# A change to a kernel

A Trainium2 kernel in raw Bass for eight cores. Each change is traced through the code before it is run; then its result is given, and at the end why.

## The inputs

From the reference program:

~~~python
kernel_name = 'mk_seq_preln_d1_jaxref_1024_773b11'
def setup_inputs(seed: int = 0):
    np.random.seed(seed)
    _w = jnp.asarray
    def _L0_attn_setup():
        import jax, jax.numpy as jnp
        import numpy as np
        key = jax.random.key(seed)
        ks = jax.random.split(key, 5)
        B, T, D = (4, 4096, 1024)
        x = jax.random.normal(ks[0], (B, T, D), dtype=jnp.float32)
        Wqkv = jax.random.normal(ks[1], (D, 3 * D), dtype=jnp.float32) * D ** (-0.5)
        bqkv = jax.random.normal(ks[2], (3 * D,), dtype=jnp.float32) * 0.02
        Wout = jax.random.normal(ks[3], (D, D), dtype=jnp.float32) * D ** (-0.5)
        bout = jax.random.normal(ks[4], (D,), dtype=jnp.float32) * 0.02
        return {'x': x, 'Wqkv': Wqkv, 'bqkv': bqkv, 'Wout': Wout, 'bout': bout}
    _L0_attn_in = _L0_attn_setup()
    def _L0_ffn_setup():
        import jax, jax.numpy as jnp
        import numpy as np
        LN_EPS = 1e-05
        def layer_norm(x, g, b):
            mu = jnp.mean(x, axis=-1, keepdims=True)
            var = jnp.mean(jnp.square(x - mu), axis=-1, keepdims=True)
            return (x - mu) * jax.lax.rsqrt(var + LN_EPS) * g + b
        def ternary_quant(w):
            scale = 1.0 / jnp.clip(jnp.mean(jnp.abs(w)), 1e-05)
            wq = jnp.clip(jnp.round(w * scale), -1.0, 1.0) / scale
            return w + jax.lax.stop_gradient(wq - w)
        key = jax.random.key(seed)
        ks = jax.random.split(key, 3)
        dim, hidden = (1024, 4096)
        B, S = (8, 1024)
        x = jax.random.normal(ks[0], (B, S, dim), dtype=jnp.float32)
        w1 = jax.random.normal(ks[1], (hidden, dim), dtype=jnp.float32) * 0.02
        w2 = jax.random.normal(ks[2], (dim, hidden), dtype=jnp.float32) * 0.02
        return {'x': x, 'ln1_g': jnp.ones((dim,), jnp.float32), 'ln1_b': jnp.zeros((dim,), jnp.float32), 'w1': w1, 'b1': jnp.zeros((hidden,), jnp.float32), 'ln2_g': jnp.ones((hidden,), jnp.float32), 'ln2_b': jnp.zeros((hidden,), jnp.float32), 'w2': w2, 'b2': jnp.zeros((dim,), jnp.float32)}
    _L0_ffn_in = _L0_ffn_setup()
    _d = {
        "L0_attn_x": _L0_attn_in["x"],
        "L0_attn_Wqkv": _L0_attn_in["Wqkv"],
        "L0_attn_bqkv": _L0_attn_in["bqkv"],
        "L0_attn_Wout": _L0_attn_in["Wout"],
        "L0_attn_bout": _L0_attn_in["bout"],
        "L0_ffn_ln1_g": _L0_ffn_in["ln1_g"],
        "L0_ffn_ln1_b": _L0_ffn_in["ln1_b"],
        "L0_ffn_w1": _L0_ffn_in["w1"],
        "L0_ffn_b1": _L0_ffn_in["b1"],
        "L0_ffn_ln2_g": _L0_ffn_in["ln2_g"],
        "L0_ffn_ln2_b": _L0_ffn_in["ln2_b"],
        "L0_ffn_w2": _L0_ffn_in["w2"],
        "L0_ffn_b2": _L0_ffn_in["b2"],
    }
    _x0 = _d["L0_attn_x"]
    _d["L0_attn_x"] = jax.random.normal(jax.random.fold_in(jax.random.key(seed), 1), (8, 4096, 1024), dtype=_x0.dtype)
    del _x0
    return _d
~~~

## The kernel

This version passes the check below. Parts that the changes do not touch are left out, as marked.

~~~python
import numpy as np
import ml_dtypes
from contextlib import ExitStack
import concourse.bass as bass
import concourse.mybir as mybir
from concourse.bass_utils import run_bass_kernel_spmd
F32 = mybir.dt.float32
BF16 = mybir.dt.bfloat16
FP8 = mybir.dt.float8e4
I8 = mybir.dt.int8
AF = mybir.ActivationFunctionType
ALU = mybir.AluOpType
AX = mybir.AxisListType
D = 1024
H = 4096
E3 = 3 * D
EPS = 1e-5
C_BQ = 0
C_G1 = 8
C_B1L = 16
C_B1F = 24
C_G2 = 56
C_B2L = 88
N_COLS = 120
NQ1 = 20
NK = 4
class Sem:
    def __init__(self, nc, es, name):
        self.h = es.enter_context(nc.semaphore(name))
        self.name = name
        self.n = 0
    def inc(self, inst, k=1):
        inst.then_inc(self.h, k)
        self.n += k
        return inst
def build_program(T):
    NT = T // 128
    NG = NT // 4
    nc = bass.Bass("TRN2", target_bir_lowering=False)
    x_d = nc.dram_tensor("x", [T, D], F32, kind="ExternalInput").ap()
    wqkv_d = nc.dram_tensor("wqkv", [D, E3], F32, kind="ExternalInput").ap()
    wout_d = nc.dram_tensor("wout", [D, D], F32, kind="ExternalInput").ap()
    w1t_d = nc.dram_tensor("w1t", [D, H], F32, kind="ExternalInput").ap()
    w2t_d = nc.dram_tensor("w2t", [H, D], F32, kind="ExternalInput").ap()
    cols_d = nc.dram_tensor("cols", [128, N_COLS], F32, kind="ExternalInput").ap()
    bkv_d = nc.dram_tensor("bkv", [1, 2 * D], F32, kind="ExternalInput").ap()
    bout_d = nc.dram_tensor("bout", [1, D], F32, kind="ExternalInput").ap()
    b2_d = nc.dram_tensor("b2", [1, D], F32, kind="ExternalInput").ap()
    out_d = nc.dram_tensor("out", [T, D], F32, kind="ExternalOutput").ap()
    x2_d = nc.dram_tensor("x2scr", [T, D], F32, kind="Internal").ap()
    zs_d = nc.dram_tensor("zscr", [4 * 128, 8 * 512], BF16, kind="Internal").ap()
# ... lines 52 to 57 left out
    def sb(name, shape, dtype):
        return es.enter_context(nc.sbuf_tensor(name, shape, dtype))
    with nc.sbuf_tensor("z1T", [128, 8 * T], BF16) as z1T:
# ... lines 61 to 70 left out
    cols = sb("cols_sb", [128, N_COLS], F32)
# ... lines 72 to 75 left out
    kvc = sb("kvc", [128, 16], F32)
# ... lines 77 to 81 left out
    def sbA(name, shape, dtype):
        return esA.enter_context(nc.sbuf_tensor(name, shape, dtype))
# ... lines 84 to 87 left out
    with nc.sbuf_tensor("kb4", [128, 4 * D], F32) as kb4:
# ... lines 89 to 93 left out
    with nc.sbuf_tensor("brow", [1, 2 * D], F32) as brow:
# ... lines 95 to 102 left out
    def sbB(name, shape, dtype):
        return esB.enter_context(nc.sbuf_tensor(name, shape, dtype))
    w1q = sbB("w1q", [128, 8 * H], FP8)
    w2q = sbB("w2q", [128, 32 * D], FP8)
    sbB("pad_wq", [128, 8 * D], BF16)
    wout = sbB("wout_sb", [128, 8 * D], BF16)
    sbB("pad_xr", [128, 4 * D], F32)
    wst2 = sbB("wst2", [128, 3 * 512], F32)
# ... lines 111 to 118 left out
    def sbC(name, shape, dtype):
        return esC.enter_context(nc.sbuf_tensor(name, shape, dtype))
# ... lines 121 to 136 left out
    tps = p1.enter_context(nc.psum_tensor("tps", [128, D], BF16))
    mis = p1.enter_context(nc.psum_tensor("mis", [128, 512], F32))
    kvps = [p1.enter_context(nc.psum_tensor(f"kvps{i}", [128, D], F32)) for i in range(3)]
    p1.close()
    p2 = ExitStack()
    q0ps = p2.enter_context(nc.psum_tensor("q0ps", [128, 512], F32))
    p2.enter_context(nc.psum_tensor("pad_mis2", [128, 512], F32))
    q1ps = p2.enter_context(nc.psum_tensor("q1ps", [128, 512], F32))
    zps = p2.enter_context(nc.psum_tensor("zps", [128, 1024], BF16))
    patt = [p2.enter_context(nc.psum_tensor(f"patt{i}", [128, D], F32)) for i in range(2)]
# ... lines 147 to 149 left out
    y1p0 = p3.enter_context(nc.psum_tensor("y1p0", [128, 512], F32))
    p3.enter_context(nc.psum_tensor("pad_mis3", [128, 512], F32))
    y1p1 = p3.enter_context(nc.psum_tensor("y1p1", [128, 512], F32))
    y2x = p3.enter_context(nc.psum_tensor("y2x", [128, 512], F32))
    y2p = [p3.enter_context(nc.psum_tensor(f"y2p{i}", [128, D], F32)) for i in range(2)]
    p3.close()
    y1p = [y1p0, y1p1]
    def S(name):
        return Sem(nc, es, name)
    xl = [S(f"xl{i}") for i in range(4)]
    wl = [S(f"wl{i}") for i in range(4)]
    w2l = [S(f"w2l{i}") for i in range(3)]
    x2s = [S(f"x2s{i}") for i in range(4)]
    x2l = [S(f"x2l{i}") for i in range(4)]
    ost = [S(f"ost{i}") for i in range(4)]
    kwl = [S(f"kwl{i}") for i in range(8)]
    vwl = [S(f"vwl{i}") for i in range(8)]
    wql = S("wql"); wol = [S(f"wol{i}") for i in range(2)]
    idl = S("idl"); coll = S("coll"); bkl = S("bkl"); bkm = S("bkm"); bkd = S("bkd"); boutl = S("boutl")
    b2l = S("b2l"); sell = S("sell")
    cini = S("cini"); gbd = S("gbd")
    bnd = S("bnd"); lsd = S("lsd"); h1d = S("h1d"); tpd = S("tpd"); hev = S("hev")
    kvm = S("kvm"); kve = S("kve"); knd = S("knd"); pd = S("pd"); acd = S("acd")
    wca = S("wca"); mrd = S("mrd"); mmm = S("mmm"); msc = S("msc"); q1d = S("q1d")
    kvf = S("kvf"); kvr = S("kvr")
    qmm = S("qmm"); qrd = S("qrd"); nad = S("nad"); qnm = S("qnm"); qns = S("qns")
    atm = S("atm"); xbd = S("xbd"); x2d = S("x2d"); rsd = S("rsd"); r2d = S("r2d"); z1d = S("z1d"); zpm = S("zpm")
    zev = S("zev"); q2d = S("q2d")
    y1d = S("y1d"); gld = S("gld"); sqd = S("sqd"); aqd = S("aqd"); h4d = S("h4d"); asd = S("asd")
    smm = S("smm"); vr2 = S("vr2"); sd2 = S("sd2"); y2d = S("y2d"); od = S("od")
    zst = [S(f"zst{i}") for i in range(4)]
    zld = [S(f"zld{i}") for i in range(4)]
    td = S("td"); ssd = S("ssd"); y2r = S("y2r")
    xb2 = S("xb2"); csm = S("csm"); rwd = S("rwd"); bcm = S("bcm"); cbd = S("cbd")
    wseq = [("m1", i) for i in range(32)] + [("m2", i) for i in range(18)]
    for i in range(14):
        wseq.append(("q1", i))
        wseq.append(("m2", 18 + i))
    wseq += [("q1", i) for i in range(14, NQ1)]
    NW = len(wseq)
# ... lines 190 to 197 left out
    STEP_M2 = wstep[m2_last] + 1
    assert wstep[q1_first] >= STEP_M1 + 3 and STEP_M2 + 1 < NT
    N1H = 2 * (32 - NQ1)
    NH = N1H + 2 * 32
    halves = [list(range(3 * t, min(3 * t + 3, NH))) for t in range(NT)]
    assert 3 * (NT - 2) >= NH
    def w1_src(i):
        c, qd = i // 4, i % 4
        return w1t_d[c * 128:(c + 1) * 128, qd * 1024:(qd + 1) * 1024]
    def w2_src(r):
        return w2t_d[r * 128:(r + 1) * 128, :]
    def w1_dst(i):
        c, qd = i // 4, i % 4
        return w1q[:, c * H + qd * 1024:c * H + (qd + 1) * 1024]
    def wslot(s):
        return wst[:, s * 1024:(s + 1) * 1024]
    def w2slot(h):
        return wst2[:, (h % 3) * 512:(h % 3 + 1) * 512]
    def half_src(h):
        if h < N1H:
            i, hh = NQ1 + h // 2, h % 2
            return w1_src(i)[:, hh * 512:(hh + 1) * 512]
        r, hh = (h - N1H) // 2, h % 2
        return w2_src(r)[:, hh * 512:(hh + 1) * 512]
    def half_dst(h):
        if h < N1H:
            i, hh = NQ1 + h // 2, h % 2
            return w1_dst(i)[:, hh * 512:(hh + 1) * 512]
        k = h - N1H
        return w2blk(k // 2, k % 2)
    def xslot(n):
        return xr[:, (n % 4) * D:(n % 4 + 1) * D]
    def x2slot(t):
        return x2r[:, (t % 4) * D:(t % 4 + 1) * D]
    def rows(dram, t):
        return dram[t * 128:(t + 1) * 128, :]
    def qblock(s, e, i):
        r, k = (e // 2, i) if s % 2 == 0 else (i, e // 2)
        o = r * 1024 + (e % 2) * 512 + k * 128
        return qT[:, o:o + 128]
    def qchunk(s, e):
        q4 = qT[:, :].rearrange("p (r k) -> p r k", r=4)
        if s % 2 == 0:
            return q4[:, e // 2, (e % 2) * 512:(e % 2 + 1) * 512]
        o = (e % 2) * 512 + (e // 2) * 128
        return q4[:, :, o:o + 128]
    def qpsum(s, e):
        if s == 0 and 2 <= e < 6:
            return patt[(e - 2) // 2][:, (e % 2) * 512:(e % 2 + 1) * 512]
        return qps[e % 2][:, :]
# ... lines 248 to 250 left out
    def kbuf(j):
        return kb4[:, j * D:(j + 1) * D] if j < NK else kb[:, :]
    def zslot(g):
        return g if g < 4 else 2 + g % 2
    def zgroup(slot):
        return z1T[:, slot * 4096:(slot + 1) * 4096]
    def ztile(n):
        zg = zgroup(n // 4).rearrange("p (c t) -> p c t", c=8)
        return zg[:, :, (n % 4) * 128:(n % 4 + 1) * 128]
    def zblock(n, c):
        o = (n // 4) * 4096 + c * 512 + (n % 4) * 128
        return z1T[:, o:o + 128]
    def zmoving(slot, c):
        return z1T[:, slot * 4096 + c * 512:slot * 4096 + (c + 1) * 512]
    def w2blk(r, hh):
        o = hh * 16384 + r * 512
        return w2q[:, o:o + 512]
    def hq(j, i):
        return h4T[:, :].rearrange("p (r t) -> p r t", r=32)[
            :, 16 * j:16 * j + 16, 256 * i:256 * i + 256]
    def s3d(st):
        return st[:, :].rearrange("p (r t) -> p r t", r=16)
    def left(p, r, u):
        o = u * 128
        if p in (1, 2):
            o += ((p - 1) * 16 + r) * 512
            return h4T[:, o:o + 128]
        if p in (4, 7):
            o += 256 + ((16 if p == 4 else 0) + r) * 512
            return h4T[:, o:o + 128]
        st = {3: s4t, 5: s1t, 6: s2t}[p]
        return st[:, r * 256 + o:r * 256 + o + 128]
    def right(p, r):
        if p == 1:
            return w2blk(r, 0)
        if p == 2:
            return w2blk(16 + r, 0)
        if p == 3:
            return w2blk(16 + r, 1)
        tw = {4: t4w, 5: t1w, 6: t2w, 7: t3w}[p]
        return tw[:, r * 512:(r + 1) * 512]
    def pbank(p, u):
        if p in (1, 6, 7):
            return y2p[0][:, u * 512:(u + 1) * 512]
        if p in (2, 5, 3):
            return y2p[1][:, u * 512:(u + 1) * 512]
        return y1p1[:, :] if u else y2x[:, :]
# ... lines 298 to 302 left out
    def y2_done(g):
        return 0 if g < 0 else 4 + 14 * g
    def rd_of(g, p, u):
        return 14 * (g - 1) + pseq.index((p, u)) + 1
    def out_order(g):
        return [4 * g + i for i in ((0, 1, 2, 3) if g == 0 else (2, 3, 0, 1))]
    stores = [t for g in range(NG) for t in out_order(g)]
    with es, nc.Block() as block:
        @block.sync
        def _(sy):
            def load_x(n):
                xl[n % 4].inc(sy.dma_start(out=xslot(n), in_=rows(x_d, n % NT)), 16)
            def store_z(g):
                sy.wait_ge(zev.h, 4 * g + 4)
                zst[g - 4].inc(sy.dma_start(out=zs_d[(g - 4) * 128:(g - 3) * 128, :],
                                            in_=zgroup(g)), 16)
# ... lines 319 to 329 left out
            for t in range(NT - 4):
                sy.wait_ge(x2s[t % 4].h, 16 * (t // 4 + 1))
                sy.wait_ge(z1d.h, t + 1)
                load_x(NT + t + 4)
                if t % 4 == 1 and 4 <= t // 4 - 1 < 7:
                    store_z(t // 4 - 1)
            for k in range(4):
# ... lines 337 to 345 left out
            for k, t in enumerate(stores):
# ... lines 347 to 351 left out
                g = k // 4
                if k % 4 == 3 and 1 <= g < 5:
                    sy.wait_ge(y1d.h, 32 * (g + 2))
                    sy.wait_ge(zst[g - 1].h, 16)
# ... lines 356 to 360 left out
        def _(gp):
# ... lines 362 to 368 left out
            def accumulate(u):
                gp.wait_ge(pd.h, u + 1)
                gp.wait_ge(acd.h, u + 1)
                acd.inc(gp.tensor_tensor(out=acc[:, :], in0=acc[:, :], in1=vb[:, :],
                                         op=ALU.add))
            for j in range(NT):
                if j >= 1:
# ... lines 376 to 380 left out
                if j == 20:
                    for c in range(6):
                        wol[0].inc(gp.dma_start(out=wout[:, c * D:(c + 1) * D],
                                                in_=wout_d[c * 128:(c + 1) * 128, :]), 16)
            accumulate(NT - 1)
            gp.wait_ge(acd.h, NT + 1)
            for c in range(6, 8):
                wol[1].inc(gp.dma_start(out=wout[:, c * D:(c + 1) * D],
                                        in_=wout_d[c * 128:(c + 1) * 128, :]), 16)
            def xb(t):
                n = NT + t
                if t == 0:
                    gp.wait_ge(boutl.h, 16)
                gp.wait_ge(xl[n % 4].h, 16 * (n // 4 + 1))
                xbd.inc(gp.tensor_tensor(out=xslot(n), in0=xslot(n), in1=boutb[:, :],
                                         op=ALU.add))
            def norm_add(s, e):
                gp.wait_ge(qrd.h, 8 * s + e + 1)
                b = sq[:, (e % 2) * 512:(e % 2 + 1) * 512]
                if e == 0:
                    if s >= 1:
                        gp.wait_ge(qnm.h, s)
                    nad.inc(gp.tensor_copy(out=nacc[:, :], in_=b))
                else:
                    gp.wait_ge(nad.h, 8 * s + e)
                    nad.inc(gp.tensor_tensor(out=nacc[:, :], in0=nacc[:, :], in1=b,
                                             op=ALU.add))
            for e in range(7):
                norm_add(0, e)
            xb(0)
            norm_add(0, 7)
            for t in range(NT):
                s, i = t // 4, t % 4
                if t + 1 < NT:
                    xb(t + 1)
                if s + 1 < NG:
                    norm_add(s + 1, 2 * i)
                    norm_add(s + 1, 2 * i + 1)
            for g in range(NG):
                for m in range(32):
                    k = 32 * g + m
                    gp.wait_ge(sqd.h, k + 1)
                    a = accq[:, (g % 2) * 512:(g % 2 + 1) * 512]
                    b = sqb[:, (m % 2) * 512:(m % 2 + 1) * 512]
                    if m == 0:
                        if g >= 2:
                            gp.wait_ge(smm.h, g - 1)
                        aqd.inc(gp.tensor_copy(out=a, in_=b))
                    else:
                        gp.wait_ge(aqd.h, k)
                        aqd.inc(gp.tensor_tensor(out=a, in0=a, in1=b, op=ALU.add))
                if g == 0:
                    gp.wait_ge(cbd.h, 2)
                for t in range(4) if g == 0 else ():
                    gp.wait_ge(x2l[t % 4].h, 16 * (t // 4 + 1))
                    xb2.inc(gp.tensor_tensor(out=x2slot(t), in0=x2slot(t),
                                             in1=beta2b[:, :], op=ALU.add))
        @block.scalar
        def _(sc):
            idl.inc(sc.dma_start(out=identb[:, :], in_=ident_d.ap()), 16)
            bkl.inc(sc.dma_start(out=brow[:, :], in_=bkv_d), 16)
            coll.inc(sc.dma_start(out=cols[:, :], in_=cols_d), 16)
            def ln_std(n, tile_scale, tile_bias):
                st = stA[:, (n % 4) * 16:(n % 4 + 1) * 16]
                sc.wait_ge(bnd.h, n + 1)
                lsd.inc(sc.activation(out=st[:, 14:15], in_=st[:, 13:14], func=AF.Sqrt,
                                      scale=tile_scale, bias=tile_bias))
            def load_w(i):
                kind, ch = wseq[i]
                src = w2_src(ch) if kind == "m2" else w1_src(ch)
                wl[i % 4].inc(sc.dma_start(out=wslot(i % 4), in_=src), 16)
            def consume(i):
                kind, ch = wseq[i]
                sc.wait_ge(wl[i % 4].h, 16 * (i // 4 + 1))
                if kind == "q1":
# ... lines 456 to 459 left out
                    wca.inc(sc.activation(out=r8[:, (ch % 2) * 1024:(ch % 2 + 1) * 1024],
                                          in_=wslot(i % 4), func=AF.Identity,
                                          scale=mc[:, 1:2], bias=cst[:, 2:3]))
                else:
                    col = ch if kind == "m1" else 32 + ch
                    wca.inc(sc.activation(out=wslot(i % 4), in_=wslot(i % 4), func=AF.Abs,
                                          accum_out=wpart[:, col:col + 1]))
                if i >= 1 and i + 3 < NW:
                    sc.wait_ge(wca.h, i)
                    load_w(i + 3)
            def h1_norm(n):
                st = stA[:, (n % 4) * 16:(n % 4 + 1) * 16]
                sc.wait_ge(rsd.h, n + 1)
                if n >= 2:
                    sc.wait_ge(tpd.h, n - 1)
                h1d.inc(sc.activation(out=h1[:, (n % 2) * D:(n % 2 + 1) * D], in_=xslot(n),
                                      func=AF.Identity, scale=st[:, 15:16],
                                      bias=st[:, 13:14]))
            def k_norm(j):
                ks = kst[:, (j % 4) * 3:(j % 4 + 1) * 3]
                sc.wait_ge(kve.h, kv_pos[j, 0] + 1)
                sc.activation(out=jk[:, :], in_=kbuf(j), func=AF.Square,
                              accum_out=ks[:, 0:1])
                sc.drain()
                knd.inc(sc.activation(out=ks[:, 1:2], in_=ks[:, 0:1], func=AF.Sqrt))
            sc.wait_ge(cini.h, 1)
            for n in range(2):
# ... lines 487 to 489 left out
            for v in range(2):
                bkd.inc(sc.activation(out=bkvb[:, v * D:(v + 1) * D], in_=kvps[v + 1][:, :],
                                      func=AF.Identity, bias=cst[:, 2:3]))
            ln_std(2, 1.0, cst[:, 0:1])
            h1_norm(2)
# ... lines 495 to 509 left out
            def load_w2(h):
                w2l[h % 3].inc(sc.dma_start(out=w2slot(h), in_=half_src(h)), 16)
            def round2(h):
                sc.wait_ge(w2l[h % 3].h, 16 * (h // 3 + 1))
                if h == N1H:
                    sc.wait_ge(msc.h, 2)
                if h >= 2:
                    sc.wait_ge(q2d.h, h - 1)
                k = 1 if h < N1H else 3
                r2d.inc(sc.activation(out=r82[:, (h % 2) * 512:(h % 2 + 1) * 512],
                                      in_=w2slot(h), func=AF.Identity,
                                      scale=mc[:, k:k + 1], bias=cst[:, 2:3]))
                if h >= 1 and h + 2 < NH:
                    sc.wait_ge(r2d.h, h)
                    load_w2(h + 2)
            def q_chunk(s, e):
                sc.wait_ge(qmm.h, 8 * s + e + 1)
                ps = qpsum(s, e)
                src = ps
                if s == 0 and e == 0:
                    sc.wait_ge(kvr.h, 1)
                    sc.wait_ge(tpd.h, NT)
                if s >= 1:
                    sc.wait_ge(atm.h, 4 * (s - 1) + e // 2 + 1)
                if s % 2 == 1:
                    src = ps.rearrange("p (r k) -> p r k", r=4)
                sc.activation(out=qchunk(s, e), in_=src, func=AF.Identity,
                              scale=kvc[:, e:e + 1], bias=kvc[:, 8 + e:9 + e])
                if s >= 1 or e >= 2:
                    sc.wait_ge(nad.h, 8 * s + e - 1)
                qrd.inc(sc.activation(out=sq[:, (e % 2) * 512:(e % 2 + 1) * 512],
                                      in_=ps, func=AF.Square,
                                      bias=cols[:, C_BQ + e:C_BQ + e + 1]))
            def z1_norm(t):
                st = stA[:, (t % 4) * 16:(t % 4 + 1) * 16]
                sc.wait_ge(rsd.h, NT + t + 1)
                if t == 0:
                    sc.wait_ge(knd.h, NT)
                if t >= 2:
                    sc.wait_ge(zpm.h, t - 1)
                z1d.inc(sc.activation(out=z1[:, (t % 2) * D:(t % 2 + 1) * D],
                                      in_=xslot(NT + t), func=AF.Identity,
                                      scale=st[:, 15:16], bias=st[:, 13:14]))
            def store_x2(t):
                x2s[t % 4].inc(sc.dma_start(out=rows(x2_d, t), in_=xslot(NT + t)), 16)
# ... lines 555 to 559 left out
            for e in range(7):
                q_chunk(0, e)
            for t in range(NT):
                s, i = t // 4, t % 4
                if t == 0:
                    q_chunk(0, 7)
                elif (t - 1) // 4 + 1 < NG:
                    q_chunk((t - 1) // 4 + 1, 2 * ((t - 1) % 4) + 1)
                if t >= 1:
                    ln_std(NT + t - 1, 1.0 + EPS, cst[:, 1:2])
                    store_x2(t - 1)
                for h in halves[t][:1]:
                    round2(h)
                if t >= 1:
                    z1_norm(t - 1)
                if i == 0:
                    sc.wait_ge(qnm.h, s + 1)
                    qns.inc(sc.activation(out=qst[:, (s % 2) * 8:(s % 2) * 8 + 4],
                                          in_=mis[:, 16:20], func=AF.Sqrt))
                for h in halves[t][1:2]:
                    round2(h)
                if s + 1 < NG:
                    q_chunk(s + 1, 2 * i)
                for h in halves[t][2:]:
                    round2(h)
            ln_std(2 * NT - 1, 1.0 + EPS, cst[:, 1:2])
            store_x2(NT - 1)
            z1_norm(NT - 1)
            def square(k):
                m = k % 32
                sc.wait_ge(gld.h, k + 1)
                if k >= 2:
                    sc.wait_ge(aqd.h, k - 1)
                sqd.inc(sc.activation(out=sqb[:, (m % 2) * 512:(m % 2 + 1) * 512],
                                      in_=h4r[:, (m % 4) * 512:(m % 4 + 1) * 512],
                                      func=AF.Square))
            sc.wait_ge(atm.h, NT)
            sc.wait_ge(msc.h, 1)
            for g in range(NG):
                for m in range(32):
# ... lines 600 to 603 left out
                    gld.inc(sc.activation(out=h4r[:, (m % 4) * 512:(m % 4 + 1) * 512],
                                          in_=y1p[m % 2][:, :], func=AF.Gelu,
                                          scale=mc[:, 0:1],
                                          bias=cols[:, C_B1F + m:C_B1F + m + 1]))
                    if m >= 1:
                        square(k - 1)
                square(32 * g + 31)
                sv = sB[:, (g % 2) * 32:(g % 2 + 1) * 32]
                sc.wait_ge(vr2.h, g + 1)
                sd2.inc(sc.activation(out=sv[:, 16:20], in_=sv[:, 12:16], func=AF.Sqrt))
                if g + 1 < NG:
                    sc.drain()
                    sc.activation(out=kst[:, 0:1], in_=cst[:, 2:3], func=AF.Gelu,
                                  bias=cst[:, 2:3])
        @block.tensor
        def _(te):
            def transposes(j):
                te.wait_ge(h1d.h, j + 1)
                if j >= 1:
                    te.wait_ge(hev.h, j)
                hs = h1[:, (j % 2) * D:(j % 2 + 1) * D]
                for c in range(8):
                    mm = te.transpose(out=tps[:, c * 128:(c + 1) * 128],
                                      in_=hs[:, c * 128:(c + 1) * 128],
                                      identity=identb[:, :])
                tpd.inc(mm)
            def kv_mm(j, v):
                idx = kv_pos[j, v]
# ... lines 632 to 635 left out
                if idx >= 3:
                    te.wait_ge(kve.h, idx - 2)
                wls = vwl if v else kwl
                ps = kvps[idx % 3]
                for c in range(8):
                    if j == 0:
                        te.wait_ge(wls[c].h, 16)
                    for hh in range(2):
                        w0 = c * 2 * D + v * D + hh * 512
                        mm = te.matmul(out=ps[:, hh * 512:(hh + 1) * 512],
                                       lhsT=zblock(j, c),
                                       rhs=wkv[:, w0:w0 + 512],
# ... lines 648 to 670 left out
                    te.wait_ge(mrd.h, 2)
                    mmm.inc(te.matmul(out=mis[:, 1:2], lhsT=onesf[:, :], rhs=mc[:, 9:10],
                                      start=True, stop=True))
                if j >= NK:
                    kv_mm(j, 1)
            def q_mm(s, e):
                k = 8 * s + e
                if k == 0:
                    te.wait_ge(wql.h, 16 * 8)
                if k == 1:
                    te.wait_ge(kve.h, 2 * NT)
                if k >= 8:
                    te.wait_ge(qrd.h, k - 1)
                elif k >= 6:
                    te.wait_ge(qrd.h, k - 5)
                for c in range(8):
                    mm = te.matmul(out=qpsum(s, e),
                                   lhsT=wq[:, c * D + e * 128:c * D + (e + 1) * 128],
                                   rhs=zmoving(s, c),
                                   start=(c == 0), stop=(c == 7))
                qmm.inc(mm)
            def column_sums(r0, r1):
                for r in range(r0, r1):
                    te.wait_ge(q2d.h, N1H + 2 * r + 2)
                    if r == 0:
                        te.wait_ge(gbd.h, 1)
                        te.wait_ge(qrd.h, 8 * NG)
                    for hh in range(2):
                        mm = te.matmul(out=qps[hh][0:4, :],
                                       lhsT=gb4[:, r * 4:(r + 1) * 4],
                                       rhs=w2blk(r, hh),
                                       start=(r == 0), stop=(r == 31))
                if r1 == 32:
                    csm.inc(mm)
            def z_transposes(t):
                te.wait_ge(z1d.h, t + 1)
                if t >= 1:
                    te.wait_ge(zev.h, t)
                zs = z1[:, (t % 2) * D:(t % 2 + 1) * D]
                for c in range(8):
                    mm = te.transpose(out=zps[:, c * 128:(c + 1) * 128],
                                      in_=zs[:, c * 128:(c + 1) * 128],
                                      identity=identb[:, :])
                zpm.inc(mm)
            def query_norms(s):
                te.wait_ge(nad.h, 8 * s + 8)
                for k in range(4):
                    mm = te.matmul(out=mis[:, 16 + k:17 + k],
                                   lhsT=nacc[:, k * 128:(k + 1) * 128],
                                   rhs=onesf[:, 0:1], start=True, stop=True)
                qnm.inc(mm)
            def attn(s, i):
                t = 4 * s + i
                if t == 0:
                    te.wait_ge(wol[0].h, 16 * 6)
                if t >= 2:
                    te.wait_ge(x2d.h, t - 1)
                if t == 0:
                    te.wait_ge(qrd.h, 6)
                for c in range(8):
                    if i == 0:
                        te.wait_ge(qrd.h, 8 * s + c + 1)
                    if t == 0 and c == 6:
                        te.wait_ge(wol[1].h, 16 * 2)
                    if i == 0 and c == 7:
                        query_norms(s)
                    for hh in range(2):
                        mm = te.matmul(out=patt[t % 2][:, hh * 512:(hh + 1) * 512],
                                       lhsT=qblock(s, c, i),
                                       rhs=wout[:, c * D + hh * 512:c * D + (hh + 1) * 512],
                                       start=(c == 0), stop=(c == 7))
                atm.inc(mm)
            for e in range(6):
                q_mm(0, e)
            te.wait_ge(acd.h, NT + 1)
            te.wait_ge(msc.h, 2)
            for e in range(8):
                mm = te.matmul(out=mis[:, 8 + e:9 + e], lhsT=acc[:, e * 128:(e + 1) * 128],
                               rhs=onesf[:, 0:1], start=True, stop=True)
            kvf.inc(mm)
            q_mm(0, 6)
            q_mm(0, 7)
            for t in range(NT):
                s, i = t // 4, t % 4
                if t == NT - 1:
                    column_sums(24, 32)
                attn(s, i)
                if s + 1 < NG:
                    q_mm(s + 1, 2 * i)
                    q_mm(s + 1, 2 * i + 1)
                elif t < NT - 1:
                    column_sums(8 * i, 8 * i + 8)
                if t >= 1:
                    z_transposes(t - 1)
            def y1_mm(g, m):
                k = 32 * g + m
                if m == 0:
                    te.wait_ge(zev.h, 4 * g + 4)
                    if g >= 4:
                        te.wait_ge(zld[g - 4].h, 16)
                if k == 0:
                    te.wait_ge(q1d.h, NQ1)
                    te.wait_ge(q2d.h, N1H)
                    te.wait_ge(rwd.h, 2)
                if k >= 2:
                    te.wait_ge(gld.h, k - 1)
# ... lines 777 to 782 left out
            def product(g, p, u):
                if p == 1:
                    if g == 1:
                        te.wait_ge(od.h, 4)
                    else:
                        te.wait_ge(y2r.h, rd_of(g - 1, 7, u))
                    te.wait_ge(h4d.h, 32 * g + 16)
                elif p == 2:
                    if g >= 2:
                        te.wait_ge(y2r.h, rd_of(g - 1, 3, u))
                    te.wait_ge(h4d.h, 32 * g + 32)
                elif p in (6, 7, 5, 3):
                    before = {6: 1, 7: 6, 5: 2, 3: 5}[p]
                    te.wait_ge(ssd.h, 4 * (g - 1) + {5: 1, 6: 2, 7: 3, 3: 4}[p])
                    te.wait_ge(y2r.h, rd_of(g, before, u))
                if g == 1 and p in (4, 6, 5, 7):
                    te.wait_ge(td.h, {5: 1, 7: 2, 6: 3, 4: 4}[p])
                for r in range(16):
                    mm = te.matmul(out=pbank(p, u), lhsT=left(p, r, u), rhs=right(p, r),
                                   start=(r == 0 and p in (1, 2, 4, 5)),
                                   stop=(r == 15), skip_group_check=True)
                y2d.inc(mm)
            def statistics(g):
                te.wait_ge(aqd.h, 32 * g + 32)
                te.wait_ge(asd.h, 32 * g + 32)
                for i in range(4):
                    te.matmul(out=mis[:, 24 + i:25 + i],
                              lhsT=accs[:, (g % 2) * 512 + i * 128:(g % 2) * 512 + (i + 1) * 128],
                              rhs=onesf[:, 0:1], start=True, stop=True)
                    mm = te.matmul(out=mis[:, 28 + i:29 + i],
                                   lhsT=accq[:, (g % 2) * 512 + i * 128:(g % 2) * 512 + (i + 1) * 128],
                                   rhs=onesf[:, 0:1], start=True, stop=True)
                smm.inc(mm)
            def y2_mm(g, i):
                t = 4 * g + i
                if t >= 2:
                    te.wait_ge(od.h, t - 1)
                else:
                    te.wait_ge(cbd.h, 2)
                for m in range(32):
# ... lines 823 to 830 left out
            for g in range(NG):
                for m in range(32):
                    y1_mm(g, m)
                    if g == 0 and m == 2:
                        z_transposes(NT - 1)
                    if g == 0 and m == 8:
                        te.wait_ge(x2d.h, NT)
                        te.wait_ge(sell.h, 16)
# ... lines 839 to 856 left out
        def _(dv):
# ... lines 858 to 862 left out
            def stats(n):
                st = stA[:, (n % 4) * 16:(n % 4 + 1) * 16]
                xs = xslot(n)
                dv.bn_stats(out=st[:, 0:6], in_=xs[:, 0:512])
                dv.bn_stats(out=st[:, 6:12], in_=xs[:, 512:1024])
                dv.drain()
                bnd.inc(dv.bn_aggr(out=st[:, 12:14], in_=st[:, 0:12]))
            def rstd(n):
                st = stA[:, (n % 4) * 16:(n % 4 + 1) * 16]
                dv.wait_ge(lsd.h, n + 1)
                dv.reciprocal(out=st[:, 15:16], in_=st[:, 14:15])
                dv.drain()
                rsd.inc(dv.scalar_tensor_tensor(out=st[:, 13:14], in0=st[:, 12:13],
                                                scalar=-1.0, in1=st[:, 15:16],
                                                op0=ALU.mult, op1=ALU.mult))
            def stats_a1(n):
                dv.wait_ge(xl[n % 4].h, 16 * (n // 4 + 1))
                stats(n)
            def clip1(q):
                dv.wait_ge(wca.h, q1_load[q] + 1)
                q1d.inc(dv.tensor_scalar(out=w1_dst(q),
                                         in0=r8[:, (q % 2) * 1024:(q % 2 + 1) * 1024],
                                         scalar1=1.0, scalar2=-1.0, op0=ALU.min,
                                         op1=ALU.max, saturate=False))
            def evac_t(n):
                dv.wait_ge(tpd.h, n + 1)
                hev.inc(dv.tensor_copy(out=ztile(n),
                                       in_=tps[:, :].rearrange("p (c t) -> p c t", c=8)))
            def evac_k(j):
                idx = kv_pos[j, 0]
                dv.wait_ge(kvm.h, idx + 1)
                if j > NK:
                    dv.wait_ge(knd.h, j)
                    dv.wait_ge(pd.h, j)
                kve.inc(dv.tensor_tensor(out=kbuf(j), in0=kvps[idx % 3][:, :],
                                         in1=bkvb[:, 0:D], op=ALU.add))
            def evac_v(j):
                idx = kv_pos[j, 1]
                dv.wait_ge(kvm.h, idx + 1)
                if j >= 1:
                    dv.wait_ge(acd.h, j + 1)
                kve.inc(dv.tensor_tensor(out=vb[:, :], in0=kvps[idx % 3][:, :],
                                         in1=bkvb[:, D:2 * D], op=ALU.add))
            def product(j):
                ks = kst[:, (j % 4) * 3:(j % 4 + 1) * 3]
                dv.wait_ge(knd.h, j + 1)
                dv.reciprocal(out=ks[:, 2:3], in_=ks[:, 1:2])
                dv.drain()
                pd.inc(dv.scalar_tensor_tensor(out=vb[:, :], in0=kbuf(j),
                                               scalar=ks[:, 2:3], in1=vb[:, :],
                                               op0=ALU.mult, op1=ALU.mult))
            def means(j):
                for w, at, last in ((0, STEP_M1, m1_last), (1, STEP_M2, m2_last)):
                    if j == at:
                        dv.wait_ge(wca.h, last + 1)
                        mrd.inc(dv.reduce_sum(out=mc[:, 8 + w:9 + w],
                                              in_=wpart[:, 32 * w:32 * w + 32], axis=AX.X))
                    if j == at + 2 or (j == NT and at + 2 == NT):
                        dv.wait_ge(mmm.h, w + 1)
                        dv.tensor_scalar(out=mc[:, 2 * w:2 * w + 1], in0=mis[:, w:w + 1],
                                         scalar1=1.0 / (H * D), scalar2=EPS,
                                         op0=ALU.mult, op1=ALU.max)
                        dv.drain()
                        msc.inc(dv.reciprocal(out=mc[:, 2 * w + 1:2 * w + 2],
                                              in_=mc[:, 2 * w:2 * w + 1]))
                        dv.drain()
            for n in range(3):
                stats_a1(n)
# ... lines 931 to 934 left out
            for j in range(NT):
                for u in range(NK) if j == NK else range(j - 1, j) if j > NK else ():
                    evac_v(u)
                    product(u)
# ... lines 939 to 943 left out
                if j + 2 < NT:
                    evac_t(j + 2)
                for i in (of_step[j - 1] if j >= 1 else []):
                    if wseq[i][0] == "q1":
                        clip1(wseq[i][1])
                means(j)
                if j == 4:
                    dv.wait_ge(coll.h, 16)
                    g3 = gb4[:, :].rearrange("p (r k) -> p r k", k=4)
                    for k0, c0 in ((0, C_G2), (2, C_B2L)):
                        src = cols[:, c0:c0 + 32]
                        dv.tensor_copy(out=g3[:, :, k0], in_=src)
                        dv.drain()
                        last = dv.tensor_tensor(out=g3[:, :, k0 + 1], in0=src,
                                                in1=g3[:, :, k0], op=ALU.subtract)
                    gbd.inc(last)
# ... lines 960 to 964 left out
            means(NT)
            def clip2(h):
                dv.wait_ge(r2d.h, h + 1)
                if h == N1H:
                    dv.wait_ge(kvm.h, 2 * NT)
                q2d.inc(dv.tensor_scalar(out=half_dst(h),
                                         in0=r82[:, (h % 2) * 512:(h % 2 + 1) * 512],
                                         scalar1=1.0, scalar2=-1.0, op0=ALU.min,
                                         op1=ALU.max, saturate=False))
            def z_evac(t):
                dv.wait_ge(zpm.h, t + 1)
                for c in range(8):
                    last = dv.tensor_scalar(
                        out=zblock(t, c),
                        in0=zps[:, c * 128:(c + 1) * 128],
                        scalar1=cols[:, C_G1 + c:C_G1 + c + 1],
                        scalar2=cols[:, C_B1L + c:C_B1L + c + 1],
                        op0=ALU.mult, op1=ALU.add)
                zev.inc(last)
            def residual(s, i):
                t = 4 * s + i
                dv.wait_ge(atm.h, t + 1)
                dv.wait_ge(xbd.h, t + 1)
                x2d.inc(dv.scalar_tensor_tensor(
                    out=xslot(NT + t), in0=patt[t % 2][:, :],
                    scalar=qst[:, (s % 2) * 8 + 4 + i:(s % 2) * 8 + 5 + i],
                    in1=xslot(NT + t), op0=ALU.mult, op1=ALU.add))
                dv.drain()
            dv.wait_ge(kvf.h, 1)
            dv.tensor_copy(out=kvc[:, 0:8], in_=mis[:, 8:16])
            dv.drain()
            kvr.inc(dv.tensor_tensor(out=kvc[:, 8:16], in0=kvc[:, 0:8],
                                     in1=cols[:, C_BQ:C_BQ + 8], op=ALU.mult))
            for t in range(NT):
                s, i = t // 4, t % 4
                if i == 0:
                    dv.wait_ge(qns.h, s + 1)
                    dv.reciprocal(out=qst[:, (s % 2) * 8 + 4:(s % 2) * 8 + 8],
                                  in_=qst[:, (s % 2) * 8:(s % 2) * 8 + 4])
                    dv.drain()
                if t == NT - 1:
                    dv.wait_ge(csm.h, 1)
                    for hh in range(2):
                        rwd.inc(dv.tensor_copy(out=rowsb[0:4, hh * 512:(hh + 1) * 512],
                                               in_=qps[hh][0:4, :]))
                residual(s, i)
                for h in halves[t][:2]:
                    clip2(h)
                stats(NT + t)
                if t >= 1:
                    z_evac(t - 1)
                rstd(NT + t)
                for h in halves[t][2:]:
                    clip2(h)
            def h4_chunk(g, m):
                k = 32 * g + m
                a = accs[:, (g % 2) * 512:(g % 2 + 1) * 512]
                hr = h4r[:, (m % 4) * 512:(m % 4 + 1) * 512]
                dv.wait_ge(gld.h, k + 1)
                if m == 0 and g >= 1:
                    dv.wait_ge(y2d.h, y2_done(g - 1))
                h4d.inc(dv.tensor_scalar(out=h4T[:, m * 512:(m + 1) * 512], in0=hr,
                                         scalar1=cols[:, C_G2 + m:C_G2 + m + 1],
                                         scalar2=None, op0=ALU.mult))
                if m == 0:
                    if g >= 2:
                        dv.wait_ge(smm.h, g - 1)
                    asd.inc(dv.tensor_copy(out=a, in_=hr))
                else:
                    dv.wait_ge(asd.h, k)
                    asd.inc(dv.tensor_tensor(out=a, in0=a, in1=hr, op=ALU.add))
            def tail(g, i):
                t = 4 * g + i
                sv = sB[:, (g % 2) * 32:(g % 2 + 1) * 32]
                xs = x2slot(t)
                dv.wait_ge(xb2.h, t + 1)
                dv.scalar_tensor_tensor(out=xs, in0=cs2b[:, :], scalar=sv[:, 28 + i:29 + i],
                                        in1=xs, op0=ALU.mult, op1=ALU.add)
                dv.wait_ge(y2d.h, t + 1)
                dv.drain()
                od.inc(dv.scalar_tensor_tensor(out=xs, in0=y2p[t % 2][:, :],
                                               scalar=sv[:, 24 + i:25 + i], in1=xs,
                                               op0=ALU.mult, op1=ALU.add))
            def weight_sum(out, in0, in1):
                for q in range(4):
                    f = slice(q * 2048, (q + 1) * 2048)
                    last = dv.tensor_tensor(out=out[:, f], in0=in0[:, f], in1=in1[:, f], saturate=False,
                                            op=ALU.subtract)
                td.inc(last)
                dv.drain()
            def moments(g):
                sv = sB[:, (g % 2) * 32:(g % 2 + 1) * 32]
                dv.wait_ge(smm.h, g + 1)
                dv.tensor_scalar(out=sv[:, 0:4], in0=mis[:, 24:28], scalar1=1.0 / H,
                                 scalar2=None, op0=ALU.mult)
                dv.tensor_scalar(out=sv[:, 4:8], in0=mis[:, 28:32], scalar1=1.0 / H,
                                 scalar2=EPS, op0=ALU.mult, op1=ALU.add)
                dv.drain()
                dv.tensor_tensor(out=sv[:, 8:12], in0=sv[:, 0:4], in1=sv[:, 0:4],
                                 op=ALU.mult)
                dv.drain()
                vr2.inc(dv.tensor_tensor(out=sv[:, 12:16], in0=sv[:, 4:8], in1=sv[:, 8:12],
                                         op=ALU.subtract))
            def factors(g):
                sv = sB[:, (g % 2) * 32:(g % 2 + 1) * 32]
                dv.wait_ge(sd2.h, g + 1)
                dv.reciprocal(out=sv[:, 20:24], in_=sv[:, 16:20])
                dv.drain()
                dv.tensor_scalar(out=sv[:, 24:28], in0=sv[:, 20:24], scalar1=mc[:, 2:3],
                                 scalar2=None, op0=ALU.mult)
                dv.scalar_tensor_tensor(out=sv[:, 28:32], in0=sv[:, 0:4], scalar=-1.0,
                                        in1=sv[:, 20:24], op0=ALU.mult, op1=ALU.mult)
                dv.drain()
            def constants(g, i):
                t = 4 * g + i
                xs = x2slot(t)
                dv.scalar_tensor_tensor(out=xs, in0=cs2b[:, :],
                                        scalar=sB[:, (g % 2) * 32 + 28 + i:(g % 2) * 32 + 29 + i],
                                        in1=xs, op0=ALU.mult, op1=ALU.add)
                dv.drain()
                dv.tensor_tensor(out=xs, in0=xs, in1=beta2b[:, :], op=ALU.add)
                dv.drain()
            def add_product(g, p, u):
                dv.wait_ge(y2d.h, y2_done(g - 1) + pseq.index((p, u)) + 1)
# ... lines 1089 to 1156 left out
    def f32(name):
        return np.asarray(inputs[name], dtype=np.float32)
    def col(v):
        return v.reshape(-1, 128).T
    bqkv = f32("L0_attn_bqkv")
    x = f32("L0_attn_x")
    cols = np.concatenate(
        [col(bqkv[0:D]), col(f32("L0_ffn_ln1_g")), col(f32("L0_ffn_ln1_b")),
         col(f32("L0_ffn_b1")), col(f32("L0_ffn_ln2_g")), col(f32("L0_ffn_ln2_b"))], axis=1)
# ... lines 1166 to 1181 left out
def kernel(**inputs):
    per_core = _shard_inputs(inputs)
    T = per_core[0]["x"].shape[0]
    nc = build_program(T)
    res = run_bass_kernel_spmd(nc, per_core, core_ids=list(range(len(per_core))))
    return np.stack([r["out"] for r in res.results], axis=0)
~~~

## The check

Each version is built for the chip and then run in the instruction-level simulator with its race detector on. The run must end, and the outputs must be finite and agree with the reference within bounds. A version can fail by a data race, a semaphore race, a deadlock, NaN or inf, wrong values, a read of memory that it has not written, or a refusal by the build. The simulator fills memory that was never written with NaN and refuses most reads of bytes that still belong to an earlier tile. The race detector takes semaphore waits and drains, with what follows from them, as order. Queue order serves between TensorE's matmuls and transposes, except in the row-tile case below; on another engine it does not order a compute instruction's write after an earlier compute instruction's read, whatever the distance. It also counts as data races, when nothing orders them, two engines on one PSUM bank and 32-partition quadrant, reads included; two matmuls from different row tiles of one tiling mode into one bank and quadrant; and two Pool instructions in which different Q7 cores both read or both write the same 16 partitions, the cores being counted from each operand's start partition. A wait on an engine's compute instruction covers its earlier compute instructions. Most reads of SBUF or PSUM bytes last written under another tensor's name are refused, padding included.

## Change 1, to the kernel above

~~~diff
--- before.py
+++ after.py
@@ -171,7 +171,7 @@
     bnd = S("bnd"); lsd = S("lsd"); h1d = S("h1d"); tpd = S("tpd"); hev = S("hev")
     kvm = S("kvm"); kve = S("kve"); knd = S("knd"); pd = S("pd"); acd = S("acd")
     wca = S("wca"); mrd = S("mrd"); mmm = S("mmm"); msc = S("msc"); q1d = S("q1d")
-    kvf = S("kvf"); kvr = S("kvr")
+    kvf = S("kvf"); q0e = S("q0e"); wsd = S("wsd")
     qmm = S("qmm"); qrd = S("qrd"); nad = S("nad"); qnm = S("qnm"); qns = S("qns")
     atm = S("atm"); xbd = S("xbd"); x2d = S("x2d"); rsd = S("rsd"); r2d = S("r2d"); z1d = S("z1d"); zpm = S("zpm")
     zev = S("zev"); q2d = S("q2d")
@@ -405,10 +405,11 @@
                     gp.wait_ge(nad.h, 8 * s + e)
                     nad.inc(gp.tensor_tensor(out=nacc[:, :], in0=nacc[:, :], in1=b,
                                              op=ALU.add))
-            for e in range(7):
+            for e in range(4):
                 norm_add(0, e)
             xb(0)
-            norm_add(0, 7)
+            for e in range(4, 8):
+                norm_add(0, e)
             for t in range(NT):
                 s, i = t // 4, t % 4
                 if t + 1 < NT:
@@ -526,15 +527,14 @@
                 sc.wait_ge(qmm.h, 8 * s + e + 1)
                 ps = qpsum(s, e)
                 src = ps
-                if s == 0 and e == 0:
-                    sc.wait_ge(kvr.h, 1)
-                    sc.wait_ge(tpd.h, NT)
+                if s % 2 == 1:
+                    src = ps.rearrange("p (r k) -> p r k", r=4)
                 if s >= 1:
                     sc.wait_ge(atm.h, 4 * (s - 1) + e // 2 + 1)
-                if s % 2 == 1:
-                    src = ps.rearrange("p (r k) -> p r k", r=4)
-                sc.activation(out=qchunk(s, e), in_=src, func=AF.Identity,
-                              scale=kvc[:, e:e + 1], bias=kvc[:, 8 + e:9 + e])
+                    sc.activation(out=qchunk(s, e), in_=src, func=AF.Identity,
+                                  bias=cols[:, C_BQ + e:C_BQ + e + 1])
+                else:
+                    sc.wait_ge(q0e.h, e + 1)
                 if s >= 1 or e >= 2:
                     sc.wait_ge(nad.h, 8 * s + e - 1)
                 qrd.inc(sc.activation(out=sq[:, (e % 2) * 512:(e % 2 + 1) * 512],
@@ -572,12 +572,12 @@
                     round2(h)
                 if t >= 1:
                     z1_norm(t - 1)
+                for h in halves[t][1:2]:
+                    round2(h)
                 if i == 0:
                     sc.wait_ge(qnm.h, s + 1)
                     qns.inc(sc.activation(out=qst[:, (s % 2) * 8:(s % 2) * 8 + 4],
                                           in_=mis[:, 16:20], func=AF.Sqrt))
-                for h in halves[t][1:2]:
-                    round2(h)
                 if s + 1 < NG:
                     q_chunk(s + 1, 2 * i)
                 for h in halves[t][2:]:
@@ -721,19 +721,16 @@
                 qnm.inc(mm)
             def attn(s, i):
                 t = 4 * s + i
-                if t == 0:
-                    te.wait_ge(wol[0].h, 16 * 6)
                 if t >= 2:
                     te.wait_ge(x2d.h, t - 1)
                 if t == 0:
                     te.wait_ge(qrd.h, 6)
                 for c in range(8):
-                    if i == 0:
+                    if t == 0:
+                        te.wait_ge(wsd.h, c + 1)
+                        te.wait_ge(q0e.h, c + 1)
+                    elif i == 0:
                         te.wait_ge(qrd.h, 8 * s + c + 1)
-                    if t == 0 and c == 6:
-                        te.wait_ge(wol[1].h, 16 * 2)
-                    if i == 0 and c == 7:
-                        query_norms(s)
                     for hh in range(2):
                         mm = te.matmul(out=patt[t % 2][:, hh * 512:(hh + 1) * 512],
                                        lhsT=qblock(s, c, i),
@@ -757,7 +754,13 @@
                 attn(s, i)
                 if s + 1 < NG:
                     q_mm(s + 1, 2 * i)
+                    if i == 0:
+                        query_norms(s)
                     q_mm(s + 1, 2 * i + 1)
+                elif i == 0:
+                    column_sums(0, 4)
+                    query_norms(s)
+                    column_sums(4, 8)
                 elif t < NT - 1:
                     column_sums(8 * i, 8 * i + 8)
                 if t >= 1:
@@ -990,14 +993,38 @@
                     scalar=qst[:, (s % 2) * 8 + 4 + i:(s % 2) * 8 + 5 + i],
                     in1=xslot(NT + t), op0=ALU.mult, op1=ALU.add))
                 dv.drain()
+            def q0_evac(e):
+                dv.wait_ge(qmm.h, e + 1)
+                q0e.inc(dv.tensor_scalar(out=qchunk(0, e), in0=qpsum(0, e),
+                                         scalar1=cols[:, C_BQ + e:C_BQ + e + 1],
+                                         scalar2=None, op0=ALU.add))
+            def scale_wout(c):
+                if c == 0:
+                    dv.wait_ge(wol[0].h, 16 * 6)
+                if c == 6:
+                    dv.wait_ge(wol[1].h, 16 * 2)
+                w = wout[:, c * D:(c + 1) * D]
+                wsd.inc(dv.tensor_scalar(out=w, in0=w, scalar1=kvc[:, c:c + 1],
+                                         scalar2=None, op0=ALU.mult))
+            dv.drain()
+            dv.wait_ge(tpd.h, NT)
+            for e in range(5):
+                q0_evac(e)
             dv.wait_ge(kvf.h, 1)
             dv.tensor_copy(out=kvc[:, 0:8], in_=mis[:, 8:16])
+            q0_evac(5)
             dv.drain()
-            kvr.inc(dv.tensor_tensor(out=kvc[:, 8:16], in0=kvc[:, 0:8],
-                                     in1=cols[:, C_BQ:C_BQ + 8], op=ALU.mult))
+            for c in range(4):
+                scale_wout(c)
+            q0_evac(6)
+            for c in range(4, 8):
+                scale_wout(c)
+            q0_evac(7)
             for t in range(NT):
                 s, i = t // 4, t % 4
                 if i == 0:
+                    for h in halves[t][:2]:
+                        clip2(h)
                     dv.wait_ge(qns.h, s + 1)
                     dv.reciprocal(out=qst[:, (s % 2) * 8 + 4:(s % 2) * 8 + 8],
                                   in_=qst[:, (s % 2) * 8:(s % 2) * 8 + 4])
@@ -1008,8 +1035,9 @@
                         rwd.inc(dv.tensor_copy(out=rowsb[0:4, hh * 512:(hh + 1) * 512],
                                                in_=qps[hh][0:4, :]))
                 residual(s, i)
-                for h in halves[t][:2]:
-                    clip2(h)
+                if i > 0:
+                    for h in halves[t][:2]:
+                        clip2(h)
                 stats(NT + t)
                 if t >= 1:
                     z_evac(t - 1)
~~~

### Trace

1. The hunks in order.
   - Semaphores: `kvr` goes; `q0e` and `wsd` come.
   - Pool: `xb(0)` moves between `norm_add(0, 3)` and `norm_add(0, 4)`.
   - `q_chunk`: for s = 0 it no longer writes `qT` and waits `q0e`; for s >= 1 it writes q + bias without the kv scale.
   - Scalar loop: the second `round2` moves ahead of the `qnm` wait.
   - `attn`: the `wol` waits and inner `query_norms` go; t = 0 waits `wsd` and `q0e`.
   - Tensor loop: `query_norms(s)` follows `q_mm(s + 1, 0)`, or sits between `column_sums(0, 4)` and `(4, 8)`.
   - Vector: `q0_evac` writes `qT`, `scale_wout` multiplies `wout` by `kvc`, and for i = 0 two `clip2` calls move before the `qns` wait.

2. Arithmetic. Before, q was (q + b)·kv per feature, with features on partitions. Now the factor is on `wout[:, c * D:(c + 1) * D]` by `kvc[:, c:c + 1]`. In `attn` the contraction is over exactly that partition within chunk c, so the product is the same. The norm used `Square` with the bias and no kv, and still does. `wout` is rounded to BF16 once more, while q is rounded without kv; the error stays at BF16 size. The in-place multiply has identical input and output patterns, so no partial overlap arises.

3. PSUM layout. `tps` is bank 0, `mis` bank 1, `kvps` banks 2 to 7. Then `q0ps` is bank 0, `q1ps` bank 2, `zps` bank 3, `patt` banks 4 to 7. `qpsum(0, e)` for e = 0..7 gives banks 0, 2, 4, 5, 6, 7, 0, 2. Do Vector and Scalar read one bank together? `q0_evac(e)` waits `qmm` e + 1, and Square waits `sc.wait_ge(q0e.h, e + 1)`, so they are ordered. Does TensorE overwrite early? `q_mm(0, 6)` waits `qrd` 1 and `q_mm(0, 7)` waits `qrd` 2; each such `qrd` follows the matching `q0e`. `q_mm(1, 0)` waits `qrd` 7 and `q_mm(1, 1)` waits 8. `attn(0, 0)` waits `qrd` 6 before touching bank 4, covering all `patt` readers. Closed.

4. `mis`, bank 1. Vector copies `mis[:, 8:16]` after `kvf` 1. The next TensorE write there is `query_norms(0)`, which waits `nad` 8; that needs `qrd` 8, hence `q0e` 8, issued on Vector after the copy and a drain. For s = 1, TensorE rewrites columns 16 to 19 after Scalar's Sqrt of s = 0: `attn(1, 0)` waits `x2d` 3, and that residual followed `dv.wait_ge(qns.h, 1)`. The same chain runs at s = 7. Closed.

5. `qT` readers and rewriters. `attn(0, 0)` waits `q0e` c + 1 for all eight c; `attn(0, 1..3)` follow on the same TensorE queue with that wait already taken. For s = 1, `q_chunk(1, e)` rewrites query block e // 2 in all four r rows after `atm` e // 2 + 1, so its s = 0 readers and the Vector writes are behind it. For s >= 1 and i = 0, `qrd` 8s + c + 1 follows the Identity write on Scalar. Closed.

6. `qT` and `sq` against earlier tenants. Scalar used to wait `kvr` and `tpd` before the first write; `kvr` carried `kvf` and so `acd` NT + 1. Now `q0_evac(0..4)` and the first Squares can run before `kvf`. Vector does `dv.drain()` and `dv.wait_ge(tpd.h, NT)` first, which orders its own earlier accesses and the transposes' reads of `h1`. Scalar's `jk` and `kbuf` use is covered by `product`'s `knd` waits on Vector, which reach NT provided `product(NT - 1)` stands in the omitted lines. Pool's reads of `vb` and `acc`, and TensorE's later read of `acc`, are not covered. Does `qT` or `sq` lie on these? The allocation lines are left out. The last `wout` chunks, 4 KiB, are loaded only after `acd` NT + 1, which fits `vb` lying under `wout`, not under `qT`. For `acc` nothing printed decides. This remains a residual risk, not a finding.

7. `kvc` and `wout`. The copy into `kvc[:, 0:8]` is followed by `q0_evac(5)` and `dv.drain()` before `scale_wout(0)`. For the race detector this same-engine read-after-write needs a wait or an explicit drain; the drain supplies it. `scale_wout(0)` waits `wol[0]` 96 and chunk 6 waits `wol[1]` 32, both the full counts. TensorE reads after `wsd` c + 1, so the dropped `wol` waits are carried by it. Closed.

8. Deadlock at the start. Vector evacuates 0..4 on `qmm` 1..5; TensorE's first six products need only earlier phase events. TensorE then needs `acd` NT + 1 and `msc` 2, both earlier work. `kvf` frees Vector; `q0_evac(5)` needs `qmm` 6. `q_mm(0, 6)` needs `qrd` 1, available from `q0e` 1. Scalar e = 6 needs `nad` 5, now after `xb(0)`. `xb(0)` needs `boutl` and the load of tile NT; their issue lines are left out, and nothing printed ties them to `nad` or `qrd`. `q0_evac(7)` follows eight scalings that wait only for DMA. It closes on the printed lines.

9. Deadlock in the main loop, t = 0. Vector waits `r2d` 1 and 2 for `clip2(0)`, `clip2(1)`. Scalar reaches `round2(0)` after `q_chunk(0, 7)`, which needs `q0e` 8 and `nad` 6, then does `round2(1)` before its `qnm` wait. Nothing there waits `qns`. TensorE does `attn(0, 0)`, `q_mm(1, 0)`, `query_norms(0)` with `nad` 8, all from s = 0. `qnm` 1 releases Sqrt, then Vector.

10. Middle trip, t = 4, halves 12, 13, 14. Scalar's `round2(12)` needs `q2d` 11, and `round2(13)` needs 12; `clip2(10)` and `clip2(11)` belong to t = 3. `z1_norm(3)` between them needs `rsd` NT + 4 and `zpm` 3 - 1 = 2, from Vector at t = 3 and TensorE at t = 2. Then `qnm` 2 needs `attn(1, 0)` (`x2d` 3, `qrd` 16) and `q_mm(2, 0)` (`qrd` 15); `q_chunk(1, 7)` opens Scalar's t = 4. No cycle. At t = 8, half 24 waits `msc` 2 and `kvm` 2·NT, long met.

11. Last group, t = 28 with NT = 32. `column_sums(0, 4)` needs `qrd` 64 and `q2d` up to 24 + 8 = 32; `(4, 8)` needs 40; 84 are done by t = 27. `query_norms(7)` falls inside an open accumulation, but that group is in banks 0 and 2 and the norms in bank 1. By the Trainium skill's PSUM page a first matmul clears bits only within its own bank, so the sums survive. Halves 84 to 87 end at t = 29, before `column_sums(24, 32)`.

12. `nacc` and `qst`. `norm_add(s + 1, 0)` waits `qnm` s + 1 before overwriting `nacc`; the later `query_norms` only delays this. `qst` slots alternate, and the rewrite at s + 2 sits behind `x2d` of the older residuals. Both `q0e` and `wsd` are raised by Vector alone, in order. All operands are legal for Vector: one PSUM input, BF16 output to SBUF.

13. No fault is established by the printed lines. The riskiest new access is Vector's `qT` write before `kvf`; `dv.drain()` with `dv.wait_ge(tpd.h, NT)` closes it for the tenants that can be inferred. A race with unseen overlap on `acc` is the leading alternative. The forecast is a pass.

Verdict before the run: it passes the check (chance of passing: 80 in 100).

### Result

The version passed the check. It also gave the right result on a Trainium2 chip.

## Why change 1 passed

A near version failed with a data race:

~~~text
PsumBankConflict: PSUM bank conflict (core 0): Activation READ(q0ps) and the earlier DVE READ(q0ps) both use PSUM bank 0, partitions 0-31, and nothing orders them: the earlier instruction is DVE instruction #355 and engine Activation is only synchronized with DVE instructions through #352.
[cut]
~~~

From that version to this one:

~~~diff
--- before.py
+++ after.py
@@ -534,4 +534,6 @@
                     sc.activation(out=qchunk(s, e), in_=src, func=AF.Identity,
                                   bias=cols[:, C_BQ + e:C_BQ + e + 1])
+                else:
+                    sc.wait_ge(q0e.h, e + 1)
                 if s >= 1 or e >= 2:
                     sc.wait_ge(nad.h, 8 * s + e - 1)
@@ -682,5 +684,4 @@
                 elif k >= 6:
                     te.wait_ge(qrd.h, k - 5)
-                    te.wait_ge(q0e.h, k - 5)
                 for c in range(8):
                     mm = te.matmul(out=qpsum(s, e),
@@ -725,5 +726,4 @@
                 if t == 0:
                     te.wait_ge(qrd.h, 6)
-                    te.wait_ge(q0e.h, 6)
                 for c in range(8):
                     if t == 0:
~~~

For s = 0 the query PSUM blocks now have two readers: `q0_evac` on Vector copies `qpsum(0, e)` into `qT`, and Scalar's Square reads the same `ps` for the norm. Both wait only on `qmm` e + 1 unless something else ties them. The check counts two engines on one PSUM bank and quadrant as a race, reads included; the PSUM page of the Trainium skill gives the same rule by bank and quadrant.

What keeps it right is the `else:` arm with `sc.wait_ge(q0e.h, e + 1)`: Square on block e starts only after Vector's read of block e has completed.

The near version lacks that arm and instead makes TensorE wait on `q0e` before reusing a bank. That orders writer against reader but not the two readers, so the message names an Activation READ and a DVE READ of `q0ps`, bank 0, partitions 0-31, with Activation synchronized with DVE only through #352, earlier than #355.

With the arm present, TensorE's own `q0e` waits become redundant: `qrd` of a block follows its `q0e`, so `te.wait_ge(qrd.h, k - 5)` and `te.wait_ge(qrd.h, 6)` cover both readers.

The trace in hindsight. The forecast was right. Step 3 decided it: it asked whether Vector and Scalar read one bank together and closed that with `sc.wait_ge(q0e.h, e + 1)`, the line the near version lacks, and it saw that each `qrd` follows its `q0e`.

Recounted: banks 0, 2, 4, 5, 6, 7, 0, 2; `qrd` 7 and 8 for `q_mm(1, 0)` and `q_mm(1, 1)`; 88 halves, with 84 to 87 ending at t = 29; `column_sums(0, 4)` up to `q2d` 32.

Step 6 rested on left-out allocation lines and partly guessed where `vb`, `acc`, `qT` and `sq` lie; step 8 rested on the unprinted load of tile NT. The simulator pass settles the race doubt over `acc` and the start-up deadlock doubt for the checker; the chip run shows a right result.

To carry over. When a second engine begins reading a PSUM block that another engine already reads, check for a wait between the two readers; waits that only hold back TensorE's next write do not order them.
